# A change to a kernel

A Trainium2 kernel in Tile for eight cores. Each change is traced through the code before it is run; then its result is given, and at the end why.

## The inputs

From the reference program:

~~~python
kernel_name = 'mk_macaron_d1_jaxref_r8_f65872'
~~~

The reference program's inputs, by name, type and shape, before any split over the cores:

~~~text
L0_attn_x: bfloat16 [16, 256, 128]
L0_attn_context: bfloat16 [2, 256, 96]
L0_attn_Wq: bfloat16 [128, 1024]
L0_attn_Wk: bfloat16 [96, 1024]
L0_attn_Wv: bfloat16 [96, 1024]
L0_attn_Wout: bfloat16 [1024, 128]
L0_attn_bout: bfloat16 [128]
L0_ffn_gate_w: bfloat16 [8, 128]
L0_ffn_gate_b: bfloat16 [8]
L0_ffn_expert_bias: bfloat16 [8]
L0_ffn_w1: bfloat16 [8, 128, 512]
L0_ffn_b1: bfloat16 [8, 512]
L0_ffn_w2: bfloat16 [8, 512, 128]
L0_ffn_b2: bfloat16 [8, 128]
~~~

## The kernel

This version passes the check below.

~~~python
from contextlib import ExitStack
from itertools import islice
from concourse import mybir
import concourse.masks as masks
F32 = mybir.dt.float32
BF16 = mybir.dt.bfloat16
I32 = mybir.dt.int32
ALU = mybir.AluOpType
ACT = mybir.ActivationFunctionType
AX = mybir.AxisListType
P = 128
D = 128
NCH = 4
NE = 8
NFF = 4
H = 8
NK = 4
C = 96
LOGIT_SCALE = 1.5 * (128 ** -0.5)
GROUPS = [(0, 1), (2, 3)]
VST = 130
SAFE = (64.0 / 1.5) ** 2
PIECES = [(0, 1), (2,), (3,)]
CAP = 96
FLAG = 2
F16 = mybir.dt.float16
GV = 512 + NK * VST
CORES = ("core_a", "core_b", "hbm")
def input_shard_spec():
    return {
        "L0_attn_x": (CORES, None, None),
        "L0_attn_Wq": (None, CORES),
        "L0_attn_Wk": (None, CORES),
        "L0_attn_Wv": (None, CORES),
        "L0_attn_Wout": (CORES, None),
    }
def kernel(tc, ins, outs):
    nc = tc.nc
    g = lambda k: ins[k][tuple(slice(None) for _ in ins[k].shape)]
    out = outs[0]
    with ExitStack() as st:
        cp = st.enter_context(tc.sbuf_pool(name="const", bufs=1))
        wk = st.enter_context(tc.sbuf_pool(name="work", bufs=2))
        ps = st.enter_context(tc.psum_pool(name="ps", bufs=1))
        def big(shape, dt=F32):
            return ps.tile(shape, dt, name="big", tag="big", bufs=4)
        def yt(shape, dt=F32):
            return ps.tile(shape, dt, name="yt", tag="yt", bufs=2)
        def sm(shape, dt=F32):
            return ps.tile(shape, dt, name="sm", tag="sm", bufs=2)
        x_sb = cp.tile([P, NCH, D], BF16, name="x_sb")
        xv = g("L0_attn_x").flatten_outer_dims().rearrange("(p c) d -> p c d", c=NCH)
        nc.sync.dma_start(out=x_sb[:], in_=xv)
        w1s = cp.tile([P, NE, 512], BF16, name="w1s")
        w1 = cp.tile([P, NE, 512], BF16, name="w1")
        w2 = cp.tile([P, NE, NFF, D], BF16, name="w2")
        def load_w1(e, n):
            nc.sync.dma_start(out=w1s[:, e:e + n, :], in_=g("L0_ffn_w1")[e:e + n].rearrange("e d f -> d e f"))
        def load_w2(e, n):
            nc.sync.dma_start(out=w2[:, e:e + n], in_=g("L0_ffn_w2")[e:e + n].rearrange("e (p j) d -> p e j d", j=NFF))
        zer = cp.tile([P, P], BF16, name="zer")
        nc.vector.memset(zer[:], 0.0)
        gw = cp.tile([NE, D], BF16, name="gw")
        nc.scalar.dma_start(out=gw[:], in_=g("L0_ffn_gate_w"))
        gb = cp.tile([P, 2, NE], BF16, name="gb")
        ctx_n = cp.tile([P, NK, C], BF16, name="ctx_n")
        idb = cp.tile([P, P], BF16, name="idb")
        masks.make_identity(nc, idb[:])
        b1z = cp.tile([P, 512], BF16, name="b1z")
        nc.vector.memset(b1z[:], 0.0)
        nc.scalar.dma_start(out=b1z[0:NE, :], in_=g("L0_ffn_b1"))
        wv = cp.tile([C, D], BF16, name="wv")
        wo = cp.tile([P, D], BF16, name="wo")
        wkk = cp.tile([C, D], BF16, name="wkk")
        wq = cp.tile([P, D], BF16, name="wq")
        b1r = cp.tile([P, NE - 2, 512], BF16, name="b1r")
        nc.gpsimd.memset(b1r[:], 0.0)
        load_w1(0, 2)
        nc.sync.dma_start(out=ctx_n[:], in_=g("L0_attn_context").flatten_outer_dims().rearrange("(p k) c -> p k c", k=NK))
        nc.sync.dma_start(out=wq[:], in_=g("L0_attn_Wq"))
        nc.sync.dma_start(out=wkk[:], in_=g("L0_attn_Wk"))
        nc.sync.dma_start(out=wv[:], in_=g("L0_attn_Wv"))
        load_w1(2, 2)
        nc.sync.dma_start(out=wo[:], in_=g("L0_attn_Wout"))
        nc.sync.dma_start(out=b1r[0:1, :, :], in_=g("L0_ffn_b1")[None, 2:NE, :])
        load_w2(0, 2)
        load_w2(2, 2)
        load_w1(4, 4)
        load_w2(4, 4)
        b2 = cp.tile([NE, D], BF16, name="b2")
        nc.sync.dma_start(out=b2[:], in_=g("L0_ffn_b2"))
        b2r = cp.tile([P, NE, D], BF16, name="b2r")
        nc.sync.dma_start(out=b2r[:], in_=g("L0_ffn_b2")[None, :, :].broadcast_to([P, NE, D]))
        bo = cp.tile([P, D], BF16, name="bo")
        nc.sync.dma_start(out=bo[:], in_=g("L0_attn_bout")[None, :].broadcast_to([P, D]))
        ones = cp.tile([P, P], BF16, name="ones")
        nc.vector.memset(ones[:], 1.0)
        eps = cp.tile([P, 1], F32, name="eps")
        nc.vector.memset(eps[:], 1e-5)
        pre = cp.tile([P, 4], BF16, name="pre")
        nc.scalar.activation(pre[:], ones[:, 0:4], ACT.Sqrt)
        mhalf = cp.tile([P, NCH], F32, name="mhalf")
        nc.vector.memset(mhalf[:], -0.5)
        gv = cp.tile([P, GV], BF16, name="gv")
        nc.gpsimd.dma_start(out=gb[:, 0, :], in_=g("L0_ffn_gate_b")[None, :].broadcast_to([P, NE]))
        nc.gpsimd.dma_start(out=gb[:, 1, :], in_=g("L0_ffn_expert_bias")[None, :].broadcast_to([P, NE]))
        rank = cp.tile([P, NCH, NE], F32, name="rank")
        tri = cp.tile([P, P], BF16, name="tri")
        ecb = cp.tile([P, NE], BF16, name="ecb")
        iot = cp.tile([P, NE * CAP], F16, name="iot")
        jcol = cp.tile([P, NE], F32, name="jcol")
        idh = cp.tile([P, P], F16, name="idh")
        oneh = cp.tile([P, P], F16, name="oneh")
        def route_consts():
            nc.gpsimd.iota(iot[:], pattern=[[1, NE * CAP]], base=0, channel_multiplier=0, allow_small_or_imprecise_dtypes=True)
            masks.make_upper_triangular(nc, tri[:], val=1.0, diag=False)
            nc.gpsimd.iota(jcol[:], pattern=[[CAP, NE]], base=0, channel_multiplier=0, allow_small_or_imprecise_dtypes=True)
            nc.gpsimd.tensor_scalar(ecb[:], jcol[:], 1.0 / P, None, ALU.mult)
        def more_consts():
            nc.gpsimd.tensor_copy(idh[:], idb[:])
            nc.gpsimd.tensor_copy(id32[:], idb[:])
            nc.gpsimd.tensor_copy(gwT32[:], gwT[:])
            nc.gpsimd.memset(oneh[:], 1.0)
            nc.gpsimd.iota(jcol[:], pattern=[[CAP, NE]], base=0, channel_multiplier=1, allow_small_or_imprecise_dtypes=True)
            nc.gpsimd.memset(gv[:, 512:].rearrange("p (k v) -> p k v", v=VST)[:, :, 128:130], 1.0)
        cmax = cp.tile([P, 3], F32, name="cmax")
        csum = cp.tile([P, 3], F32, name="csum")
        lg1 = cp.tile([P, NCH, NE], F32, name="lg1")
        amat = cp.tile([P, P], BF16, name="amat")
        ez = cp.tile([P, 4, P], BF16, name="ez")
        nc.vector.memset(ez[:], 0.0)
        gb32 = cp.tile([P, NE], F32, name="gb32")
        gwT = cp.tile([P, NE], BF16, name="gwT")
        gwT32 = cp.tile([P, NE], F32, name="gwT32")
        id32 = cp.tile([P, P], F32, name="id32")
        sgw = cp.tile([P, NE], F32, name="sgw")
        every = cp.tile([P, 8, GV], BF16, name="every")
        def fold_w1(e):
            f_p = big([P, 512])
            nc.tensor.matmul(f_p[:], amat[:], w1s[:, e, :], start=True, stop=e >= 2)
            if e < 2:
                nc.tensor.matmul(f_p[:], ez[:, e, :], b1z[:], start=False, stop=True)
                nc.scalar.copy(w1[:, e, :], f_p[:])
            else:
                nc.vector.tensor_tensor(w1[:, e, :], f_p[:], b1r[:, e - 2, :], ALU.add)
        ms4 = cp.tile([P, NCH, NE], F32, name="ms4")
        micro = []
        def tick():
            if micro and next(micro[0], micro) is micro:
                micro.clear()
        class Phase:
            pass
        def norm_stats(S, mv, rs, mid=None):
            n, cs, x = S.n, S.cs, S.x
            stats = wk.tile([P, n, 6], F32, name="stats")
            for i, c in enumerate(cs):
                nc.vector.bn_stats(stats[:, i, :], x[:, c, :])
            if mid is not None:
                mid()
            for i, c in enumerate(cs):
                nc.vector.bn_aggr(mv[:, i, :], stats[:, i, :])
            ve = wk.tile([P, n], F32, name="ve")
            if n == NCH:
                nc.scalar.activation(ve[:], mv[:, :, 1], ACT.Sqrt, bias=eps[:])
                nc.vector.tensor_tensor(ms4[:], sgw[:, None, :].broadcast_to([P, n, NE]), mv[:, :, 0:1].broadcast_to([P, n, NE]), ALU.mult)
                nc.vector.reciprocal(rs, ve[:])
                S.mv, S.rs = mv, rs
                return
            nc.vector.tensor_scalar(ve[:], mv[:, :, 1], 1e-5, None, ALU.add)
            nc.gpsimd.tensor_tensor(rs, ve[:], mhalf[:, 0:n], ALU.pow)
            S.mv, S.rs = mv, rs
        def norm_rows(S, one=False, eng=nc.vector):
            n, cs, x, mv, rs = S.n, S.cs, S.x, S.mv, S.rs
            f = 1 if one else 0
            if S.hi is None:
                S.hi = wk.tile([P, n, D], BF16, name="hi")
                if one:
                    nc.gpsimd.memset(S.hi[:, :, 0:1], 1.0)
            for i, c in enumerate(cs):
                eng.tensor_scalar(S.hi[:, i, f:], x[:, c, f:], mv[:, i, 0:1], rs[:, i:i + 1], ALU.subtract, ALU.mult)
        def act_rows(S, nmr):
            for i, c in enumerate(S.cs):
                nc.scalar.activation(S.hi[:, i, 1:], S.x[:, c, 1:], ACT.Identity, bias=nmr[:, i:i + 1], scale=S.rs[:, i:i + 1])
        def norm_T(S):
            n = S.n
            t_p = sm([P, n * P], BF16)
            for i in range(n):
                nc.tensor.transpose(t_p[:, i * P:(i + 1) * P], S.hi[:, i, :], idb[:])
            S.t_p = t_p
        def norm_hiT(S):
            S.hiT = wk.tile([P, S.n * P], BF16, name="hiT")
            nc.vector.tensor_copy(S.hiT[:], S.t_p[:])
        def norm_steps(S, one=False):
            S.hi = None
            mv = wk.tile([P, S.n, 2], F32, name="mv")
            rs = wk.tile([P, S.n], F32, name="rs")
            norm_stats(S, mv, rs[:])
            yield
            norm_rows(S, one=one)
            yield
            norm_T(S)
            norm_hiT(S)
            yield
        def gate_steps(S, low):
            n, cs, x = S.n, S.cs, S.x
            a = slice(cs[0], cs[-1] + 1)
            sh = [P, n, NE]
            T = lambda name, shape=sh, dt=F32: wk.tile(shape, dt, name=f"{name}{n}")
            src = [x[:, c, :] for c in cs]
            dt, idt, gwt = (F32, id32, gwT32) if low else (BF16, idb, gwT)
            t_p = sm([P, n * P], dt)
            for i, r in enumerate(src):
                nc.tensor.transpose(t_p[:, i * P:(i + 1) * P], r, idt[:])
            xT = T("xT", [P, n * P], dt)
            if S is TA:
                nc.vector.tensor_copy(xT[:], t_p[:])
            else:
                nc.scalar.copy(xT[:], t_p[:])
            yield
            lg_p = sm(sh)
            for i in range(n):
                nc.tensor.matmul(lg_p[:, i, :], xT[:, i * P:(i + 1) * P], gwt[:], start=True, stop=True)
            yield
            mv, rs = S.mv, S.rs
            ms = ms4
            if n != NCH:
                ms = T("ms")
                nc.vector.tensor_tensor(ms[:], sgw[:, None, :].broadcast_to(sh), mv[:, :, 0:1].broadcast_to(sh), ALU.mult)
            l0 = T("l0")
            nc.vector.tensor_tensor(l0[:], lg_p[:], ms[:], ALU.subtract)
            yield
            S.lg = lg1 if n == NCH else T("lg")
            if n == NCH:
                l1 = T("l1")
                nc.vector.tensor_tensor(l1[:], l0[:], rs[:, :, None].broadcast_to(sh), ALU.mult)
                nc.vector.tensor_tensor(S.lg[:], l1[:], gb32[:, None, :].broadcast_to(sh), ALU.add)
            else:
                for i in range(n):
                    nc.vector.scalar_tensor_tensor(S.lg[:, i, :], l0[:, i, :], rs[:, i:i + 1], gb32[:], ALU.mult, ALU.add)
            yield
            mx = T("mx", [P, n])
            nc.vector.tensor_reduce(mx[:], S.lg[:], op=ALU.max, axis=AX.X)
            yield
            S.oh = T("oh", sh, BF16)
            nc.vector.tensor_tensor(S.oh[:], S.lg[:], mx[:, :, None].broadcast_to(sh), ALU.is_ge)
            yield
        def route_steps(S, r):
            n, oh = S.n, S.oh
            sh = [P, n, NE]
            T = lambda name, shape=sh, dt=F32: wk.tile(shape, dt, name=f"{name}{n}")
            pos = sm(sh)
            nc.tensor.matmul(pos[:], ones[:], ecb[:, None, :].broadcast_to(sh), start=True, stop=False)
            nc.tensor.matmul(pos[:, 1::2, :], ones[:], oh[:, 0::2, :], start=False, stop=False)
            nc.tensor.matmul(pos[:], tri[:], oh[:], start=False, stop=True)
            ct = (yt if n == NCH else sm)([P, n // 2, NE])
            nc.tensor.matmul(ct[:], ones[:], oh[:, 0::2, :], start=True, stop=False)
            nc.tensor.matmul(ct[:], ones[:], oh[:, 1::2, :], start=False, stop=True)
            yield
            p1 = T("p1")
            nc.vector.tensor_tensor(p1[:], pos[:], oh[:], ALU.mult)
            yield
            sl = T("sl", [P, n])
            nc.vector.tensor_reduce(sl[:], p1[:], op=ALU.add, axis=AX.X)
            yield
            S.pd = T("pd", [P, n, NE * CAP], BF16)
            for i in range(n):
                nc.vector.tensor_scalar(S.pd[:, i, :], iot[:], sl[:, i:i + 1], None, ALU.is_equal)
                yield
            nc.vector.tensor_reduce(cmax[:, r:r + 1], ct[:], op=ALU.max, axis=AX.XY)
            nc.vector.tensor_reduce(csum[:, r:r + 1], ct[:], op=ALU.add, axis=AX.XY)
            yield
            dg = T("dg", [P, n, P], F16)
            for i in range(n):
                nc.gpsimd.tensor_scalar(dg[:, i, :], idh[:], sl[:, i:i + 1], None, ALU.mult)
            yield
            sr_p = sm([P, n * P])
            nc.tensor.matmul(sr_p[:], oneh[:], dg[:].rearrange("p n t -> p (n t)"), start=True, stop=True)
            sr = T("sr", [P, n * P], F16)
            nc.scalar.copy(sr[:], sr_p[:])
            yield
            S.pc = T("pc", [P, NE, n * P], BF16)
            for e in range(NE):
                nc.vector.tensor_scalar(S.pc[:, e, :], sr[:], jcol[:, e:e + 1], None, ALU.is_equal)
                yield
        class Sparse:
            def __init__(self, R, i0, S, acc, dst):
                self.R, self.i0, self.S, self.acc, self.dst = R, i0, S, acc, dst
                self.xg, self.hs, self.ys = {}, {}, {}
            def disp(self, q):
                xg_p = big([P, 4, CAP])
                for i in range(2):
                    nc.tensor.matmul(xg_p[:].rearrange("p e s -> p (e s)"), self.S.hi[:, i, :], self.R.pd[:, self.i0 + i, q * 4 * CAP:(q + 1) * 4 * CAP], start=i == 0, stop=i == 1)
                xg = self.xg[q] = wk.tile([P, 4, CAP], BF16, name="xg", bufs=4)
                nc.scalar.copy(xg[:], xg_p[:])
            def head(self, e):
                hs = self.hs[e] = wk.tile([P, NFF, CAP], BF16, name="hs", bufs=4)
                h_p = big([P, NFF, CAP])
                for j in range(NFF):
                    nc.tensor.matmul(h_p[:, j, :], w1[:, e, :].rearrange("d (p j) -> d j p", j=NFF)[:, j, :], self.xg[e // 4][:, e % 4, :], start=True, stop=True)
                nc.scalar.activation(hs[:], h_p[:], ACT.Relu)
            def tail(self, e):
                q, k = divmod(e, 2)
                if k == 0:
                    self.y_p = yt([P, 2, D])
                hs = self.hs.pop(e)
                for j in range(NFF):
                    nc.tensor.matmul(self.y_p[:CAP, k, :], hs[:, j, :], w2[:, e, j, :], start=j == 0, stop=j == NFF - 1)
                if k == 1:
                    ys = self.ys[q] = wk.tile([P, 2, D], BF16, name="ys", bufs=8)
                    nc.vector.tensor_tensor(ys[:CAP], self.y_p[:CAP], b2r[:CAP, q * 2:(q + 1) * 2, :], ALU.add)
            def comb(self, i):
                c_p = big([P, D])
                t = self.i0 + i
                for e in range(NE):
                    nc.tensor.matmul(c_p[:], self.R.pc[:CAP, e, t * P:(t + 1) * P], self.ys[e // 2][:CAP, e % 2, :], start=e == 0, stop=e == NE - 1)
                c = self.S.cs[i]
                nc.vector.scalar_tensor_tensor(self.dst(i), c_p[:], 0.5, self.S.x[:, c, :], ALU.mult, ALU.add)
        def ffn_setup(x, cs):
            S = Phase()
            S.x, S.cs, S.n = x, cs, len(cs)
            return S
        def onehot_T(S):
            N = S.n * P
            ot_p = sm([NE, N], BF16)
            for i in range(S.n):
                nc.tensor.transpose(ot_p[:, i * P:(i + 1) * P], S.ohb[:, i, :], idb[:])
            S.ohT = wk.tile([NE, N], BF16, name="ohT")
            nc.scalar.copy(S.ohT[:], ot_p[:])
        def add_b2(S, acc, first):
            b_p = sm([P, S.n, D])
            for i in range(S.n):
                nc.tensor.matmul(b_p[:, i, :], S.ohT[:, i * P:(i + 1) * P], b2[:], start=True, stop=True)
            if len(first) == S.n:
                a = slice(S.cs[0], S.cs[-1] + 1)
                nc.vector.tensor_tensor(acc[:, a, :], acc[:, a, :], b_p[:], ALU.add)
                return
            for i, c in enumerate(S.cs):
                src = acc if i in first else S.x
                nc.vector.tensor_tensor(acc[:, c, :], src[:, c, :], b_p[:, i, :], ALU.add)
        def ffn_main(S, acc, idx, dst=None, first=False, bias=(3, 5)):
            n = len(idx)
            N = n * P
            per = 512 // N
            tok = slice(idx[0] * P, (idx[-1] + 1) * P)
            def head(e):
                hs = wk.tile([P, NFF, N], BF16, name=f"hs{n}", bufs=3 if n > 1 else 4)
                for jj in range(0, NFF, per):
                    h_p = big([P, per, N])
                    for j in range(jj, jj + per):
                        nc.tensor.matmul(h_p[:, j - jj, :], w1[:, e, :].rearrange("d (p j) -> d j p", j=NFF)[:, j, :], S.hiT[:, tok], start=True, stop=True)
                    nc.scalar.activation(hs[:, jj:jj + per, :], h_p[:], ACT.Relu)
                return hs
            def tail(e, hs):
                y_p = yt([P, n, D])
                for i in range(n):
                    for j in range(NFF):
                        nc.tensor.matmul(y_p[:, i, :], hs[:, j, i * P:(i + 1) * P], w2[:, e, j, :], start=(j == 0), stop=(j == NFF - 1))
                for i, k in enumerate(idx):
                    c = S.cs[k]
                    src = S.x if first and e == 0 else acc
                    to = dst[:, i * D:(i + 1) * D] if (dst is not None and e == NE - 1) else acc[:, c, :]
                    nc.vector.scalar_tensor_tensor(to, y_p[:, i, :], S.ohh[:, k, e:e + 1], src[:, c, :], ALU.mult, ALU.add)
                if first and e == bias[0]:
                    onehot_T(S)
                if first and e == bias[1]:
                    add_b2(S, acc, idx)
            return head, tail
        def attn_phase(x, cs, acc):
            S = Phase()
            S.x, S.cs, S.n, S.acc = x, cs, len(cs), acc
            n, N = S.n, S.n * P
            def pro():
                a = slice(cs[0], cs[-1] + 1)
                yield from norm_steps(S)
                nc.gpsimd.tensor_tensor(acc[:, a, :], x[:, a, :], bo[:, None, :].broadcast_to([P, n, D]), ALU.add)
                yield
            def head(h):
                ex = wk.tile([P, NK, N], BF16, name="ex", bufs=3)
                for kk in range(0, NK, 2):
                    s_p = big([P, 2, N])
                    for k in (kk, kk + 1):
                        nc.tensor.matmul(s_p[:, k - kk, :], every[:, h, k * P:(k + 1) * P], S.hiT[:], start=True, stop=True)
                    nc.scalar.activation(ex[:, kk:kk + 2, :], s_p[:], ACT.Exp, scale=LOGIT_SCALE)
                return ex
            def tail(h, ex):
                o_p = yt([P, n, 256])
                for i in range(n):
                    for k in range(NK):
                        nc.tensor.matmul(o_p[:, i, 0:129], ex[:, k, i * P:(i + 1) * P], every[:, h, 512 + k * VST:512 + k * VST + 129], start=(k == 0), stop=(k == NK - 1))
                tick()
                rc = wk.tile([P, n, 1], F32, name="rc")
                nc.vector.reciprocal(rc[:], o_p[:, :, 128:129])
                tick()
                for i, c in enumerate(cs):
                    nc.vector.scalar_tensor_tensor(acc[:, c, :], o_p[:, i, 0:128], rc[:, i, :], acc[:, c, :], ALU.mult, ALU.add)
                    tick()
            return pro(), (head, tail)
        safe = cp.tile([P, 1], F32, name="safe")
        ctxT = cp.tile([C, NK * P], BF16, name="ctxT")
        wT = cp.tile([P, P + 2 * C], BF16, name="wT")
        qv = cp.tile([C, 2, P], BF16, name="qv")
        sq = cp.tile([P, 512], BF16, name="sq")
        def prep():
            t_p = sm([C, NK, P], BF16)
            for k in range(NK):
                nc.tensor.transpose(t_p[:, k, :], ctx_n[:, k, :], idb[:])
            nc.scalar.copy(ctxT[:], t_p[:].rearrange("c k p -> c (k p)"))
            yield
            t_p = sm([P, P + 2 * C], BF16)
            nc.tensor.transpose(t_p[:, 0:P], wq[:], idb[:])
            nc.tensor.transpose(t_p[:, P:P + C], wkk[:], idb[:C, :C])
            nc.tensor.transpose(t_p[:, P + C:], wv[:], idb[:C, :C])
            nc.scalar.copy(wT[:], t_p[:])
            yield
            m_p = sm([C, 2, P])
            nc.tensor.matmul(m_p[:, 0, :], wT[:, P:P + C], wT[:, 0:P], start=True, stop=True)
            nc.tensor.matmul(m_p[:, 1, :], wT[:, P + C:], wo[:], start=True, stop=True)
            nc.scalar.copy(qv[:], m_p[:])
            yield
            gg_p = big([P, 512])
            nc.tensor.matmul(gg_p[:], qv[:, 0, :], ctxT[:], start=True, stop=True)
            nc.scalar.copy(gv[:, 0:512], gg_p[:])
            vo_p = big([P, NK, D])
            for k in range(NK):
                nc.tensor.matmul(vo_p[:, k, :], ctxT[:, k * P:(k + 1) * P], qv[:, 1, :], start=True, stop=True)
            nc.scalar.copy(gv[:, 512:].rearrange("p (k v) -> p k v", v=VST)[:, :, 0:128], vo_p[:])
            yield
            with tc.collective(replica_groups=[list(range(8))], shared_outs=[every[:]], sems=1) as cc:
                (recv,) = cc.sems
                cc.remote_dma_broadcast_einops(every[:], gv[:], remote_sem=recv, repeat="R p f -> S p R f")
                cc.wait_inc(recv, 16, acquire=[every[:]])
            nc.gpsimd.tensor_tensor(sq[:], gv[:, 0:512], gv[:, 0:512], ALU.mult)
            yield
            n_p = big([P, 512])
            nc.tensor.matmul(n_p[:], ones[:], sq[:], start=True, stop=True)
            nm = cp.tile([P, 1], F32, name="nm")
            nc.vector.tensor_reduce(nm[:], n_p[:], op=ALU.max, axis=AX.X)
            nc.vector.tensor_scalar(safe[:], nm[:], SAFE, None, ALU.is_le)
            yield
        NG = len(GROUPS)
        x1 = [cp.tile([P, NCH, D], F32, name=f"x1_{i}") for i in range(NG)]
        x2 = [cp.tile([P, NCH, D], F32, name=f"x2_{i}") for i in range(NG)]
        x3 = [cp.tile([P, NCH, D], F32, name=f"x3_{i}") for i in range(NG)]
        width = [len(cs) * D + FLAG * (i == 0) for i, cs in enumerate(PIECES)]
        mine = [cp.tile([P, w], BF16, name=f"mine_{i}") for i, w in enumerate(width)]
        fulls = [cp.tile([P, 8, width[0]], BF16, name="full_a"), cp.tile([P, 8, 2 * D], BF16, name="full_b")]
        full = [fulls[0][:], fulls[1][:, :, 0:D], fulls[1][:, :, D:]]
        SA, SB = (ffn_setup(x_sb, cs) for cs in GROUPS)
        TA, TB = (ffn_setup(x2[i], cs) for i, cs in enumerate(GROUPS))
        attn = [attn_phase(x1[i], cs, x2[i]) for i, cs in enumerate(GROUPS)]
        S4 = ffn_setup(x_sb, (0, 1, 2, 3))
        def out_rows(c):
            j = [i for i, cs in enumerate(PIECES) if c in cs][0]
            k = c - PIECES[j][0]
            return mine[j][:, k * D:(k + 1) * D]
        F1 = [Sparse(S4, 2 * i, S, x1[i], lambda j, i=i: x1[i][:, 2 * i + j, :]) for i, S in enumerate((SA, SB))]
        F2 = [Sparse(S, 0, S, x3[i], lambda j, i=i: out_rows(2 * i + j)) for i, S in enumerate((TA, TB))]
        def sparse_pro(S, r):
            S.hi = None
            mv = wk.tile([P, S.n, 2], F32, name="mv")
            rs = wk.tile([P, S.n], F32, name="rs")
            gate = gate_steps(S, True)
            norm_stats(S, mv, rs[:])
            norm_rows(S, one=True, eng=nc.gpsimd)
            yield
            next(gate)
            yield
            yield from gate
            yield from route_steps(S, r)
        def advance(gen, k=1):
            for _ in range(k):
                if next(gen, StopIteration) is StopIteration:
                    return
        def exhaust(gen):
            for _ in gen:
                pass
        def chain(*gs):
            for x in gs:
                yield from x
        E = mybir.EngineType
        wup = big([P, P])
        def warm(k):
            for _ in range(k):
                nc.tensor.matmul(wup[:], zer[:], zer[:], start=True, stop=True)
        pr = prep()
        mv4 = cp.tile([P, NCH, 2], F32, name="mv4")
        rs4 = cp.tile([P, NCH], F32, name="rs4")
        S4.mv, S4.rs = mv4, rs4
        for i, S in enumerate((SA, SB)):
            S.mv, S.rs = mv4[:, 2 * i:2 * i + 2, :], rs4[:, 2 * i:2 * i + 2]
        for S in (SA, SB):
            S.hi = wk.tile([P, S.n, D], BF16, name="hi")
            nc.vector.memset(S.hi[:, :, 0:1], 1.0)
        gate = gate_steps(S4, False)
        def start():
            route_consts()
            nc.vector.tensor_copy(amat[:], idb[:])
            nc.vector.tensor_copy(ez[:, :, 0], idb[:, 0:4])
            nc.vector.memset(amat[0:1, :], -1.0)
            nc.vector.memset(amat[0:1, 0:1], 0.0)
            warm(19)
            g_p = yt([P, NE], BF16)
            nc.tensor.transpose(g_p[:], gw[:], idb[:NE, :NE])
            nc.scalar.copy(gwT[:], g_p[:])
            next(gate)
            s_p = yt([P, NE])
            nc.tensor.matmul(s_p[:], ones[:], gwT[:], start=True, stop=True)
            norm_stats(S4, mv4, rs4[:], lambda: nc.vector.tensor_copy(sgw[:], s_p[:]))
            norm_rows(SB, one=True, eng=nc.gpsimd)
            more_consts()
            nc.gpsimd.iota(rank[:], pattern=[[0, NCH], [-1, NE]], base=NE, channel_multiplier=0, allow_small_or_imprecise_dtypes=True)
            nc.vector.tensor_tensor(gb32[:], gb[:, 0, :], gb[:, 1, :], ALU.add)
            warm(5)
            next(gate)
            nc.vector.scalar_tensor_tensor(nmr[:], mv4[:, :, 0], -1.0, rs4[:], ALU.mult, ALU.mult)
            act_rows(SA, nmr[:, 0:2])
            fold_w1(0)
            fold_w1(1)
            advance(gate, 4)
            advance(route, 5)
            next(pr)
            F1[0].disp(0)
            F1[0].disp(1)
            fold_w1(2)
            next(pr)
            fold_w1(3)
            advance(route, 4)
            next(pr)
        nmr = cp.tile([P, NCH], F32, name="nmr")
        route = route_steps(S4, 0)
        fills = {}
        def at(u, gen, k=1):
            fills.setdefault(u, []).append((gen, k))
        def once(f, *a):
            f(*a)
            yield
        pending = []
        def run(u):
            for gen, k in fills.get(u, ()):
                advance(gen, k)
        pending = []
        def flush():
            while pending:
                t, a = pending.pop(0)
                t(*a)
        def unit(name, lag, head, tail, k):
            r = head(k)
            pending.append((tail, (k,) if r is None else (k, r)))
            run(f"{name}{k}m")
            while len(pending) > lag:
                t, a = pending.pop(0)
                t(*a)
            while micro:
                tick()
            run(f"{name}{k}")
        def ffn_units(F, name, lag=2):
            for e in range(NE):
                unit(name, lag, F.head, F.tail, e)
        def attn_units(m, name):
            for h in range(H):
                unit(name, 1, *m, h)
        pros = [a[0] for a in attn]
        rt = [sparse_pro(S, 1 + i) for i, S in enumerate((TA, TB))]
        for e in range(4, NE):
            at(f"F1A{e - 4}", once(fold_w1, e))
        at("F1A0", pr)
        at("F1A1", pr)
        at("F1A1", route)
        at("F1A3", route, 4)
        at("F1A5", route, 9)
        for e in (0, 1):
            at(f"F1A{6 + e}", once(F1[1].disp, e))
        for c in (0, 1):
            at("F1B2", once(F1[0].comb, c))
        for u, k in (("F1B2", 1), ("F1B5", 1), ("F1B.", 9)):
            at(u, pros[0], k)
        for c in (0, 1):
            at("F1B.", once(F1[1].comb, c))
        for u in (1, 3, 5, 6):
            at(f"AA{u}", pros[1])
        at("AA2", pr, 9)
        def short(gen, k):
            micro.append(islice(gen, k))
            yield
        def weave(*gens):
            gens = list(gens)
            while gens:
                for x in list(gens):
                    if next(x, gens) is gens:
                        gens.remove(x)
            yield
        a, b = rt
        at("AB0", a)
        at("AB1m", a)
        at("AB2m", a)
        at("AB2m", short(a, 4))
        at("AB4m", a)
        at("AB4m", short(a, 4))
        at("AB5m", a, 2)
        for q in (0, 1):
            at("AB6m", once(F2[0].disp, q))
        at("AB7m", a)
        at("AB.", b)
        at("F2A2", b)
        at("F2A2", a, 3)
        at("F2A3", b)
        at("F2A3", weave(islice(b, 4), islice(a, 5)))
        at("F2A6", b)
        at("F2A6", weave(islice(b, 4)))
        at("F2A.", once(F2[0].comb, 0))
        for q in (0, 1):
            at("F2A.", once(F2[1].disp, q))
        at("F2A.", once(F2[0].comb, 1))
        at("F2B0", b, 2)
        def flag():
            m = cp.tile([P, 1], F32, name="cmx")
            nc.vector.tensor_reduce(m[:], cmax[:], op=ALU.max, axis=AX.X)
            t = cp.tile([P, 1], F32, name="ctot")
            nc.vector.tensor_reduce(t[:], csum[:], op=ALU.add, axis=AX.X)
            nc.vector.tensor_scalar(t[:], t[:], 4.0 * 256, safe[:], ALU.is_equal, ALU.mult)
            nc.vector.tensor_scalar(mine[0][:, 2 * D:], m[:].broadcast_to([P, FLAG]), CAP + 0.5, t[:], ALU.is_le, ALU.mult)
            yield
        at("F2B0", flag())
        at("F2B3", b)
        at("F2B4", b, 4)
        at("F2B6", b, 4)
        with tc.manual_schedule(engines={E.PE, E.DVE, E.Activation, E.Pool}):
            start()
            ffn_units(F1[0], "F1A")
            ffn_units(F1[1], "F1B")
            flush()
            run("F1B.")
            attn_units(attn[0][1], "AA")
            attn_units(attn[1][1], "AB")
            flush()
            run("AB.")
            ffn_units(F2[0], "F2A", 3)
            flush()
            run("F2A.")
            ffn_units(F2[1], "F2B")
            flush()
            for c in (0, 1):
                F2[1].comb(c)
        ov = out[:, :, :].flatten_outer_dims().rearrange("(r p c) d -> p r c d", r=8, p=P)
        with tc.collective(replica_groups=[list(range(8))], shared_outs=[f[:] for f in fulls], sems=len(PIECES)) as cc:
            for i in range(len(PIECES)):
                cc.remote_dma_broadcast_einops(full[i], mine[i][:], remote_sem=cc.sems[i], repeat="R p f -> S p R f")
            for i in range(len(PIECES)):
                cc.wait_inc(cc.sems[i], 16, acquire=[full[i]])
        for i, cs in enumerate(GROUPS):
            nc.sync.dma_start(out=ov[:, :, cs[0]:cs[-1] + 1, :], in_=fulls[i][:, :, 0:2 * D].rearrange("p r (c d) -> p r c d", d=D))
        def attention_with_max(x, cs, acc):
            S = Phase()
            S.x, S.cs, S.n = x, cs, len(cs)
            for _ in norm_steps(S):
                pass
            a = slice(cs[0], cs[-1] + 1)
            nc.gpsimd.tensor_tensor(acc[:, a, :], x[:, a, :], bo[:, None, :].broadcast_to([P, S.n, D]), ALU.add)
            for h in range(H):
                for i, c in enumerate(cs):
                    s_p = big([P, 512])
                    nc.tensor.matmul(s_p[:], S.hiT[:, i * P:(i + 1) * P], every[:, h, 0:512], start=True, stop=True)
                    mx = wk.tile([P, 1], F32, name="amx")
                    nc.vector.tensor_reduce(mx[:], s_p[:], op=ALU.max, axis=AX.X)
                    nb = wk.tile([P, 1], F32, name="anb")
                    nc.vector.tensor_scalar(nb[:], mx[:], -LOGIT_SCALE, None, ALU.mult)
                    ex = wk.tile([P, 512], BF16, name="aex")
                    sums = wk.tile([P, 1], F32, name="asum")
                    nc.scalar.activation(ex[:], s_p[:], ACT.Exp, bias=nb[:], scale=LOGIT_SCALE, accum_out=sums[:])
                    t_p = sm([P, NK, P], BF16)
                    for k in range(NK):
                        nc.tensor.transpose(t_p[:, k, :], ex[:, k * P:(k + 1) * P], idb[:])
                    eT = wk.tile([P, NK, P], BF16, name="aeT")
                    nc.vector.tensor_copy(eT[:], t_p[:])
                    o_p = yt([P, D])
                    for k in range(NK):
                        nc.tensor.matmul(o_p[:], eT[:, k, :], every[:, h, 512 + k * VST:512 + k * VST + 128], start=(k == 0), stop=(k == NK - 1))
                    rc = wk.tile([P, 1], F32, name="arc")
                    nc.vector.reciprocal(rc[:], sums[:])
                    nc.vector.scalar_tensor_tensor(acc[:, c, :], o_p[:], rc[:], acc[:, c, :], ALU.mult, ALU.add)
        def gate_rows(S, lg):
            n = S.n
            T = lambda name, shape, dt=F32: wk.tile(shape, dt, name=f"{name}f")
            mx, wm = T("mx", [P, n]), T("wm", [P, n])
            nc.vector.tensor_reduce(mx[:], lg, op=ALU.max, axis=AX.X)
            wr = T("wr", [P, n, NE])
            for i in range(n):
                nc.vector.scalar_tensor_tensor(wr[:, i, :], lg[:, i, :], mx[:, i:i + 1], rank[:, i, :], ALU.is_ge, ALU.mult)
            nc.vector.tensor_reduce(wm[:], wr[:], op=ALU.max, axis=AX.X)
            S.ohh, S.ohb = T("ohh", [P, n, NE]), T("ohb", [P, n, NE], BF16)
            for i in range(n):
                nc.vector.tensor_scalar(S.ohh[:, i, :], wr[:, i, :], wm[:, i:i + 1], 0.5, ALU.is_equal, ALU.mult)
            nc.vector.tensor_copy(S.ohb[:], S.ohh[:])
        okm = cp.tile([P, 1], F32, name="okm")
        nc.vector.tensor_reduce(okm[:], fulls[0][:, :, 2 * D], op=ALU.min, axis=AX.X)
        okv = cp.tile([P, 1], I32, name="okv")
        nc.vector.tensor_copy(okv[:], okm[:])
        ok = nc.values_load(okv[0:1, 0:1], min_val=0, max_val=1, skip_runtime_bounds_check_because="the result of comparisons")
        with tc.If(ok == 0, preferred_fallthrough_block=False):
            for i, cs in enumerate(GROUPS):
                S = (SA, SB)[i]
                S.hi = None
                norm_rows(S, one=True)
                norm_T(S)
                norm_hiT(S)
                gate_rows(S, lg1[:, cs[0]:cs[-1] + 1, :])
                head, tail = ffn_main(S, x1[i], (0, 1), first=True)
                for e in range(NE):
                    tail(e, head(e))
                attention_with_max(x1[i], cs, x2[i])
                S = ffn_setup(x2[i], cs)
                for _ in norm_steps(S, one=True):
                    pass
                for _ in gate_steps(S, True):
                    pass
                gate_rows(S, S.lg[:])
                for j, piece in enumerate(PIECES):
                    if piece[0] in cs:
                        head, tail = ffn_main(S, x3[i], [cs.index(c) for c in piece], dst=mine[j], first=piece[0] == cs[0])
                        for e in range(NE):
                            tail(e, head(e))
            with tc.collective(replica_groups=[list(range(8))], shared_outs=[f[:] for f in fulls], sems=len(PIECES)) as cc:
                for i in range(len(PIECES)):
                    cc.remote_dma_broadcast_einops(full[i], mine[i][:], remote_sem=cc.sems[i], repeat="R p f -> S p R f")
                for i in range(len(PIECES)):
                    cc.wait_inc(cc.sems[i], 16, acquire=[full[i]])
            for i, cs in enumerate(GROUPS):
                nc.sync.dma_start(out=ov[:, :, cs[0]:cs[-1] + 1, :], in_=fulls[i][:, :, 0:2 * D].rearrange("p r (c d) -> p r c d", d=D))
~~~

## The check

Each version is built for the chip and then run in the instruction-level simulator with its race detector on. The run must end, and the outputs must be finite and agree with the reference within bounds. A version can fail by a data race, a semaphore race, a deadlock, NaN or inf, wrong values, a read of memory that it has not written, or a refusal by the build. The simulator fills memory that was never written with NaN and refuses most reads of bytes that still belong to an earlier tile. Tile gives a tile its slot at its first write; tiles of one tag take their slots in the order in which the code first writes them, while other ready work may be reordered; a deadlock over slots is found when the kernel is built.

## Change 1, to the kernel above

~~~diff
--- before.py
+++ after.py
@@ -73,8 +73,8 @@
         wo = cp.tile([P, D], BF16, name="wo")
         wkk = cp.tile([C, D], BF16, name="wkk")
         wq = cp.tile([P, D], BF16, name="wq")
-        b1r = cp.tile([P, NE - 2, 512], BF16, name="b1r")
-        nc.gpsimd.memset(b1r[:], 0.0)
+        b1r = [cp.tile([P, n, 512], BF16, name=f"b1r{n}") for n in (2, 4)]
+        nc.vector.memset(b1r[0][:], 0.0)
         load_w1(0, 2)
         nc.sync.dma_start(out=ctx_n[:], in_=g("L0_attn_context").flatten_outer_dims().rearrange("(p k) c -> p k c", k=NK))
         nc.sync.dma_start(out=wq[:], in_=g("L0_attn_Wq"))
@@ -82,11 +82,25 @@
         nc.sync.dma_start(out=wv[:], in_=g("L0_attn_Wv"))
         load_w1(2, 2)
         nc.sync.dma_start(out=wo[:], in_=g("L0_attn_Wout"))
-        nc.sync.dma_start(out=b1r[0:1, :, :], in_=g("L0_ffn_b1")[None, 2:NE, :])
+        nc.sync.dma_start(out=b1r[0][0:1, :, :], in_=g("L0_ffn_b1")[None, 2:4, :])
         load_w2(0, 2)
         load_w2(2, 2)
         load_w1(4, 4)
         load_w2(4, 4)
+        nc.gpsimd.dma_start(out=gb[:, 0, :], in_=g("L0_ffn_gate_b")[None, :].broadcast_to([P, NE]))
+        nc.gpsimd.dma_start(out=gb[:, 1, :], in_=g("L0_ffn_expert_bias")[None, :].broadcast_to([P, NE]))
+        tri = cp.tile([P, P], BF16, name="tri")
+        ecb = cp.tile([P, NE], BF16, name="ecb")
+        iot = cp.tile([P, NE * CAP], F16, name="iot")
+        jcol = cp.tile([P, NE], F32, name="jcol")
+        idh = cp.tile([P, P], F16, name="idh")
+        oneh = cp.tile([P, P], F16, name="oneh")
+        nc.gpsimd.iota(iot[:], pattern=[[1, NE * CAP]], base=0, channel_multiplier=0, allow_small_or_imprecise_dtypes=True)
+        masks.make_upper_triangular(nc, tri[:], val=1.0, diag=False)
+        nc.gpsimd.iota(jcol[:], pattern=[[CAP, NE]], base=0, channel_multiplier=0, allow_small_or_imprecise_dtypes=True)
+        nc.gpsimd.tensor_scalar(ecb[:], jcol[:], 1.0 / P, None, ALU.mult)
+        nc.gpsimd.memset(b1r[1][:], 0.0)
+        nc.sync.dma_start(out=b1r[1][0:1, :, :], in_=g("L0_ffn_b1")[None, 4:NE, :])
         b2 = cp.tile([NE, D], BF16, name="b2")
         nc.sync.dma_start(out=b2[:], in_=g("L0_ffn_b2"))
         b2r = cp.tile([P, NE, D], BF16, name="b2r")
@@ -102,20 +116,7 @@
         mhalf = cp.tile([P, NCH], F32, name="mhalf")
         nc.vector.memset(mhalf[:], -0.5)
         gv = cp.tile([P, GV], BF16, name="gv")
-        nc.gpsimd.dma_start(out=gb[:, 0, :], in_=g("L0_ffn_gate_b")[None, :].broadcast_to([P, NE]))
-        nc.gpsimd.dma_start(out=gb[:, 1, :], in_=g("L0_ffn_expert_bias")[None, :].broadcast_to([P, NE]))
         rank = cp.tile([P, NCH, NE], F32, name="rank")
-        tri = cp.tile([P, P], BF16, name="tri")
-        ecb = cp.tile([P, NE], BF16, name="ecb")
-        iot = cp.tile([P, NE * CAP], F16, name="iot")
-        jcol = cp.tile([P, NE], F32, name="jcol")
-        idh = cp.tile([P, P], F16, name="idh")
-        oneh = cp.tile([P, P], F16, name="oneh")
-        def route_consts():
-            nc.gpsimd.iota(iot[:], pattern=[[1, NE * CAP]], base=0, channel_multiplier=0, allow_small_or_imprecise_dtypes=True)
-            masks.make_upper_triangular(nc, tri[:], val=1.0, diag=False)
-            nc.gpsimd.iota(jcol[:], pattern=[[CAP, NE]], base=0, channel_multiplier=0, allow_small_or_imprecise_dtypes=True)
-            nc.gpsimd.tensor_scalar(ecb[:], jcol[:], 1.0 / P, None, ALU.mult)
         def more_consts():
             nc.gpsimd.tensor_copy(idh[:], idb[:])
             nc.gpsimd.tensor_copy(id32[:], idb[:])
@@ -123,8 +124,8 @@
             nc.gpsimd.memset(oneh[:], 1.0)
             nc.gpsimd.iota(jcol[:], pattern=[[CAP, NE]], base=0, channel_multiplier=1, allow_small_or_imprecise_dtypes=True)
             nc.gpsimd.memset(gv[:, 512:].rearrange("p (k v) -> p k v", v=VST)[:, :, 128:130], 1.0)
-        cmax = cp.tile([P, 3], F32, name="cmax")
-        csum = cp.tile([P, 3], F32, name="csum")
+        cmax = cp.tile([P, 4], F32, name="cmax")
+        csum = cp.tile([P, 4], F32, name="csum")
         lg1 = cp.tile([P, NCH, NE], F32, name="lg1")
         amat = cp.tile([P, P], BF16, name="amat")
         ez = cp.tile([P, 4, P], BF16, name="ez")
@@ -142,33 +143,27 @@
                 nc.tensor.matmul(f_p[:], ez[:, e, :], b1z[:], start=False, stop=True)
                 nc.scalar.copy(w1[:, e, :], f_p[:])
             else:
-                nc.vector.tensor_tensor(w1[:, e, :], f_p[:], b1r[:, e - 2, :], ALU.add)
-        ms4 = cp.tile([P, NCH, NE], F32, name="ms4")
+                nc.vector.tensor_tensor(w1[:, e, :], f_p[:], b1r[e // 4][:, e % 4 if e >= 4 else e - 2, :], ALU.add)
         micro = []
         def tick():
             if micro and next(micro[0], micro) is micro:
                 micro.clear()
         class Phase:
             pass
-        def norm_stats(S, mv, rs, mid=None):
+        def norm_stats(S, mv, rs):
             n, cs, x = S.n, S.cs, S.x
             stats = wk.tile([P, n, 6], F32, name="stats")
             for i, c in enumerate(cs):
                 nc.vector.bn_stats(stats[:, i, :], x[:, c, :])
-            if mid is not None:
-                mid()
             for i, c in enumerate(cs):
                 nc.vector.bn_aggr(mv[:, i, :], stats[:, i, :])
+            S.mv, S.rs = mv, rs
             ve = wk.tile([P, n], F32, name="ve")
-            if n == NCH:
+            if S is SA or S is SB:
                 nc.scalar.activation(ve[:], mv[:, :, 1], ACT.Sqrt, bias=eps[:])
-                nc.vector.tensor_tensor(ms4[:], sgw[:, None, :].broadcast_to([P, n, NE]), mv[:, :, 0:1].broadcast_to([P, n, NE]), ALU.mult)
-                nc.vector.reciprocal(rs, ve[:])
-                S.mv, S.rs = mv, rs
-                return
+                return ve
             nc.vector.tensor_scalar(ve[:], mv[:, :, 1], 1e-5, None, ALU.add)
             nc.gpsimd.tensor_tensor(rs, ve[:], mhalf[:, 0:n], ALU.pow)
-            S.mv, S.rs = mv, rs
         def norm_rows(S, one=False, eng=nc.vector):
             n, cs, x, mv, rs = S.n, S.cs, S.x, S.mv, S.rs
             f = 1 if one else 0
@@ -222,27 +217,23 @@
                 nc.tensor.matmul(lg_p[:, i, :], xT[:, i * P:(i + 1) * P], gwt[:], start=True, stop=True)
             yield
             mv, rs = S.mv, S.rs
-            ms = ms4
-            if n != NCH:
-                ms = T("ms")
-                nc.vector.tensor_tensor(ms[:], sgw[:, None, :].broadcast_to(sh), mv[:, :, 0:1].broadcast_to(sh), ALU.mult)
+            ms = T("ms")
+            nc.vector.tensor_tensor(ms[:], sgw[:, None, :].broadcast_to(sh), mv[:, :, 0:1].broadcast_to(sh), ALU.mult)
             l0 = T("l0")
             nc.vector.tensor_tensor(l0[:], lg_p[:], ms[:], ALU.subtract)
             yield
-            S.lg = lg1 if n == NCH else T("lg")
-            if n == NCH:
-                l1 = T("l1")
-                nc.vector.tensor_tensor(l1[:], l0[:], rs[:, :, None].broadcast_to(sh), ALU.mult)
-                nc.vector.tensor_tensor(S.lg[:], l1[:], gb32[:, None, :].broadcast_to(sh), ALU.add)
+            if low:
+                S.lg = T("lg")[:]
             else:
-                for i in range(n):
-                    nc.vector.scalar_tensor_tensor(S.lg[:, i, :], l0[:, i, :], rs[:, i:i + 1], gb32[:], ALU.mult, ALU.add)
+                S.lg = lg1[:, a, :]
+            for i in range(n):
+                nc.vector.scalar_tensor_tensor(S.lg[:, i, :], l0[:, i, :], rs[:, i:i + 1], gb32[:], ALU.mult, ALU.add)
             yield
             mx = T("mx", [P, n])
-            nc.vector.tensor_reduce(mx[:], S.lg[:], op=ALU.max, axis=AX.X)
+            nc.vector.tensor_reduce(mx[:], S.lg, op=ALU.max, axis=AX.X)
             yield
             S.oh = T("oh", sh, BF16)
-            nc.vector.tensor_tensor(S.oh[:], S.lg[:], mx[:, :, None].broadcast_to(sh), ALU.is_ge)
+            nc.vector.tensor_tensor(S.oh[:], S.lg, mx[:, :, None].broadcast_to(sh), ALU.is_ge)
             yield
         def route_steps(S, r):
             n, oh = S.n, S.oh
@@ -252,7 +243,7 @@
             nc.tensor.matmul(pos[:], ones[:], ecb[:, None, :].broadcast_to(sh), start=True, stop=False)
             nc.tensor.matmul(pos[:, 1::2, :], ones[:], oh[:, 0::2, :], start=False, stop=False)
             nc.tensor.matmul(pos[:], tri[:], oh[:], start=False, stop=True)
-            ct = (yt if n == NCH else sm)([P, n // 2, NE])
+            ct = (yt if S is SA or S is SB else sm)([P, n // 2, NE])
             nc.tensor.matmul(ct[:], ones[:], oh[:, 0::2, :], start=True, stop=False)
             nc.tensor.matmul(ct[:], ones[:], oh[:, 1::2, :], start=False, stop=True)
             yield
@@ -448,12 +439,11 @@
         SA, SB = (ffn_setup(x_sb, cs) for cs in GROUPS)
         TA, TB = (ffn_setup(x2[i], cs) for i, cs in enumerate(GROUPS))
         attn = [attn_phase(x1[i], cs, x2[i]) for i, cs in enumerate(GROUPS)]
-        S4 = ffn_setup(x_sb, (0, 1, 2, 3))
         def out_rows(c):
             j = [i for i, cs in enumerate(PIECES) if c in cs][0]
             k = c - PIECES[j][0]
             return mine[j][:, k * D:(k + 1) * D]
-        F1 = [Sparse(S4, 2 * i, S, x1[i], lambda j, i=i: x1[i][:, 2 * i + j, :]) for i, S in enumerate((SA, SB))]
+        F1 = [Sparse(S, 0, S, x1[i], lambda j, i=i: x1[i][:, 2 * i + j, :]) for i, S in enumerate((SA, SB))]
         F2 = [Sparse(S, 0, S, x3[i], lambda j, i=i: out_rows(2 * i + j)) for i, S in enumerate((TA, TB))]
         def sparse_pro(S, r):
             S.hi = None
@@ -485,15 +475,28 @@
         pr = prep()
         mv4 = cp.tile([P, NCH, 2], F32, name="mv4")
         rs4 = cp.tile([P, NCH], F32, name="rs4")
-        S4.mv, S4.rs = mv4, rs4
         for i, S in enumerate((SA, SB)):
             S.mv, S.rs = mv4[:, 2 * i:2 * i + 2, :], rs4[:, 2 * i:2 * i + 2]
         for S in (SA, SB):
             S.hi = wk.tile([P, S.n, D], BF16, name="hi")
             nc.vector.memset(S.hi[:, :, 0:1], 1.0)
-        gate = gate_steps(S4, False)
+        nmr = cp.tile([P, NCH], F32, name="nmr")
+        route = [route_steps(S, i) for i, S in enumerate((SA, SB))]
+        def top1(S, gate, mid):
+            j = S.cs[0]
+            ve = norm_stats(S, S.mv, S.rs)
+            yield
+            if mid:
+                mid()
+            next(gate)
+            next(gate)
+            yield
+            nc.vector.reciprocal(S.rs, ve[:])
+            nm = nmr[:, j:j + 2]
+            nc.vector.scalar_tensor_tensor(nm, S.mv[:, :, 0], -1.0, S.rs, ALU.mult, ALU.mult)
+            yield
+            yield from gate
         def start():
-            route_consts()
             nc.vector.tensor_copy(amat[:], idb[:])
             nc.vector.tensor_copy(ez[:, :, 0], idb[:, 0:4])
             nc.vector.memset(amat[0:1, :], -1.0)
@@ -502,32 +505,48 @@
             g_p = yt([P, NE], BF16)
             nc.tensor.transpose(g_p[:], gw[:], idb[:NE, :NE])
             nc.scalar.copy(gwT[:], g_p[:])
-            next(gate)
+            gates = [gate_steps(S, False) for S in (SA, SB)]
+            for gate in gates:
+                next(gate)
             s_p = yt([P, NE])
             nc.tensor.matmul(s_p[:], ones[:], gwT[:], start=True, stop=True)
-            norm_stats(S4, mv4, rs4[:], lambda: nc.vector.tensor_copy(sgw[:], s_p[:]))
+            def consts():
+                nc.vector.tensor_copy(sgw[:], s_p[:])
+                nc.vector.tensor_tensor(gb32[:], gb[:, 0, :], gb[:, 1, :], ALU.add)
+            ta, tb = (top1(S, gate, consts if S is SA else None) for S, gate in zip((SA, SB), gates))
+            next(ta)
+            warm(5)
+            next(ta)
+            next(ta)
+            act_rows(SA, nmr[:, 0:2])
+            fold_w1(0)
+            next(tb)
+            next(ta)
+            next(ta)
+            next(tb)
+            next(ta)
+            ra, rb = route
+            next(ra)
+            fold_w1(1)
+            next(tb)
             norm_rows(SB, one=True, eng=nc.gpsimd)
             more_consts()
             nc.gpsimd.iota(rank[:], pattern=[[0, NCH], [-1, NE]], base=NE, channel_multiplier=0, allow_small_or_imprecise_dtypes=True)
-            nc.vector.tensor_tensor(gb32[:], gb[:, 0, :], gb[:, 1, :], ALU.add)
-            warm(5)
-            next(gate)
-            nc.vector.scalar_tensor_tensor(nmr[:], mv4[:, :, 0], -1.0, rs4[:], ALU.mult, ALU.mult)
-            act_rows(SA, nmr[:, 0:2])
-            fold_w1(0)
-            fold_w1(1)
-            advance(gate, 4)
-            advance(route, 5)
+            next(ra)
+            next(tb)
+            next(ra)
+            next(tb)
+            advance(ra, 2)
             next(pr)
             F1[0].disp(0)
             F1[0].disp(1)
             fold_w1(2)
+            next(tb)
             next(pr)
+            next(rb)
             fold_w1(3)
-            advance(route, 4)
+            advance(rb, 4)
             next(pr)
-        nmr = cp.tile([P, NCH], F32, name="nmr")
-        route = route_steps(S4, 0)
         fills = {}
         def at(u, gen, k=1):
             fills.setdefault(u, []).append((gen, k))
@@ -560,14 +579,20 @@
             for h in range(H):
                 unit(name, 1, *m, h)
         pros = [a[0] for a in attn]
-        rt = [sparse_pro(S, 1 + i) for i, S in enumerate((TA, TB))]
+        rt = [sparse_pro(S, 2 + i) for i, S in enumerate((TA, TB))]
         for e in range(4, NE):
             at(f"F1A{e - 4}", once(fold_w1, e))
         at("F1A0", pr)
         at("F1A1", pr)
-        at("F1A1", route)
-        at("F1A3", route, 4)
-        at("F1A5", route, 9)
+        ra, rb = route
+        at("F1A1", ra, 2)
+        at("F1A3", ra, 4)
+        at("F1A1", rb)
+        at("F1A3", rb)
+        at("F1A5", ra, 5)
+        at("F1A6", rb, 1)
+        for e in (0, 2, 4, 6):
+            at(f"F1B{e}", rb, 2)
         for e in (0, 1):
             at(f"F1A{6 + e}", once(F1[1].disp, e))
         for c in (0, 1):
@@ -713,7 +738,7 @@
                     pass
                 for _ in gate_steps(S, True):
                     pass
-                gate_rows(S, S.lg[:])
+                gate_rows(S, S.lg)
                 for j, piece in enumerate(PIECES):
                     if piece[0] in cs:
                         head, tail = ffn_main(S, x3[i], [cs.index(c) for c in piece], dst=mine[j], first=piece[0] == cs[0])
~~~

### Trace

1. Hunks, in diff order.
 - `b1r` becomes two const tiles, `b1r2` and `b1r4`. The first is cleared by VectorE.
 - The `b1r` load splits into `[None, 2:4, :]` and `[None, 4:NE, :]`. The `gb` loads and the `iot`, `tri`, `jcol`, `ecb` instructions move out of `route_consts` to before the manual block, and `b1r[1]` is cleared by GpSimd.
 - `cmax` and `csum` widen to four columns.
 - `fold_w1` takes a new index into `b1r`. `ms4` goes.
 - `norm_stats` loses `mid` and returns `ve` for SA and SB.
 - `gate_steps` always makes `ms`. `S.lg` becomes an access pattern.
 - `ct` uses tag `yt` for SA and SB.
 - `S4` goes; F1 uses `Sparse(S, 0, S, ...)`.
 - `top1` and a new interleaving in `start` replace the four-chunk gate.
 - Fills are respread, `rt` uses columns `2 + i`, and the fallback passes `S.lg`.

2. `b1r` indices. e=2 gives `b1r[0][:, 0]`, e=3 gives `[:, 1]`, e=4 gives `b1r[1][:, 0]`, e=7 gives `[:, 3]`. The loads put bias rows 2..3 and 4..7 in those places, on partition 0, over a clear of all 128 partitions. `amat` row 0 is zero in column 0 and -1 elsewhere, as before, and the fold adds the same bias. Each tile has its own name in a pool of bufs=1, so neither clear waits for the other. The add still has one PSUM input and one SBUF input. Closed.

3. Is `jcol` overwritten before `ecb` reads it? The order in code is iota (multiplier 0), `tensor_scalar(ecb...)`, and later the iota of `more_consts` with multiplier 1. Tile tracks the write after read. `pc` reads `jcol` only in F1A3 and later, after `more_consts`. `idh` and `oneh` are also written in `more_consts`, and their first reads (`dg`, `sr_p`) come at F1A1 and F1A3. `gb` is loaded before `gb32` adds it in `consts`. Closed.

4. Statistics. `next(ta)` runs `bn_stats`, `bn_aggr` into `mv4[:, 0:2, :]`, and `Sqrt` into `ve`. The second `next(ta)` copies `sgw` from `s_p`, adds `gb32`, then steps the gate twice: `lg_p` matmuls, then `ms` and `l0`. The third writes `rs4[:, 0:2]` by reciprocal and `nmr[:, 0:2]`. Only then does `act_rows(SA, nmr[:, 0:2])` read both. The gate's `lg` step reads `rs` on the fourth step, after its write. For SB, `norm_rows(SB, ...)` on GpSimd follows the third `next(tb)`, which wrote `rs4[:, 2:4]`. `S.hi` column 0 is set before `start`. No unwritten read.

5. Do the generator counts reach every step? `top1` has six yields: stats, l0, rs, lg, mx, oh. The calls on `ta` before `ra, rb = route` number 3 + 2 + 1 = 6, so `SA.oh` exists when `next(ra)` runs `n, oh = S.n, S.oh`. The calls on `tb`: one after `fold_w1(0)`, one between the `ta` calls, one after `fold_w1(1)`, two between the `ra` steps, one after `fold_w1(2)`, also six. `next(rb)` comes after the sixth. Closed.

6. Route counts. The yields of n=2 are pos, p1, sl, pd0, pd1, cmax, dg, sr, pc0..pc7, sixteen in all.
 - `ra` takes 1+1+1+2 = 5 in `start`, so `SA.pd` is complete before `F1[0].disp(0)`. F1A1 takes 2 (cmax, dg), F1A3 takes 4 (sr, pc0..2), F1A5 takes 5 (pc3..7). Sum 16, before `F1[0].comb` at F1B2.
 - `rb` takes 1 + 4 = 5 in `start`, so `SB.pd` is complete before `F1[1].disp` at F1A6. F1A1 gives cmax, F1A3 dg, F1A6 sr, then F1B0, 2, 4, 6 take two `pc` each: eight. The last is at F1B6, and `F1[1].comb` runs at "F1B.". Complete.

7. Slots of `yt`, bufs=2. The writes run `g_p`, `s_p`, `ct` of SA, `ct` of SB, then `y_p`. `ct` of SA needs the release of `g_p`, done by the copy to `gwT`; `ct` of SB needs that of `s_p`, done by the copy to `sgw`. Both `ct` tiles are then held together, taking both slots. Would `y_p` of `tail(0)` wait on a read issued behind it on VectorE? With lag 2, `pending` has 1 entry at F1A0, 2 at F1A1, 3 at F1A2, so `tail(0)` is emitted in unit F1A2. The fills of F1A1 include `ra, 2` and `rb`, which emit both pairs of cmax and csum reductions earlier. Both slots are free by then, and no cycle forms.

8. Slots of `sm`, bufs=2. In order: t_p of SA, t_p of SB, lg_p of SA, lg_p of SB, pos of SA, prep t_p, prep second t_p, pos of SB, m_p. It is enough for each that the tile two before it and all before that are gone. For lg_p of SA that takes the SA copy to `xT`; for lg_p of SB the SB copy. For pos of SA it takes `l0` of SA, and for prep's t_p `l0` of SB, both emitted earlier. For the second prep t_p it takes p1 of SA, the first `next(ra)` after `more_consts`. For pos of SB it takes the `ctxT` copy, and for m_p the `wT` copy. Every releasing reader precedes its waiter in code.

9. Cross-engine cycle under manual order? PE: t_p pair, s_p, warm, lg_p SA, fold 0, lg_p SB, pos SA. ACT: `gwT`, both `xT`, sqrt SA, two activations, `w1` copy 0, sqrt SB. DVE: bn SA, `sgw`, `gb32`, `l0` SA, rs SA, bn SB, lg SA, mx SA, `l0` SB, oh SA. Each edge goes back to an earlier emission; sqrt SB waits on bn SB, and pos SA on oh SA. All edges follow code order, so no cycle exists.

10. Shared work tags. SA and SB now use `pd2`, `pc2`, `oh2`, `xT2` along with TA and TB, two slots each. TA's `pd` waits for `F1[0].disp`, TA's `pc` for `F1[0].comb` at F1B2, TB's `pc` for `F1[1].comb` at "F1B."; all these are emitted before the A and B attention fills that need them. `xT2` holds BF16 for SA and SB and F32 for TA and TB; a tag takes the largest size. The `pd4` and `pc4` tiles are gone, so space falls.

11. Flag. Each `csum` column counts 256, and four make 1024 = `4.0 * 256`. Columns 0, 1 come from `route`, 2, 3 from `rt`, so all four are written before `flag()` at F2B0, whose preceding `b, 2` is unchanged. In the old four-chunk route the pair counts and `pos[:, 1::2]` also worked per pair, so slots keep the same numbers, and `i0 = 0` matches the two-chunk `pd` and `pc`.

12. Fallback. `gate_rows(S, lg1[:, cs...])` reads rows written by both gates; `gate_rows(S, S.lg)` gets an access pattern, which `lg[:, i, :]` slices. `S.mv` and `S.rs` lie in the const tiles `mv4` and `rs4`. No name `S4`, `ms4` or `route_consts` remains in use.

13. PSUM bits. `lg_p` uses start=True in disjoint columns, each a complete product; the Trainium skill's PSUM page says first_mm clears bits, not data, so the earlier chunk's values remain. The accumulating `pos` and `ct` groups lie in separate tiles, hence separate banks. Closed.

14. Weighing. No fault was found. The riskiest new access is the first `y_p` with both `yt` slots held by the two `ct` tiles; `at("F1A1", rb)` together with `at("F1A1", ra, 2)` closes it. A pass is forecast.

Verdict before the run: it passes the check (chance of passing: 90 in 100).

### Result

The version passed the check.

## Why change 1 passed

A near version deadlocked:

~~~text
concourse.bass_interp.DeadlockException: Deadlock detected!
Tile sm_362 (needed by I-363, InstMatmult from kernel.py::247) is waiting for a slot of tag 'sm' (without tag= or offset=, a tile's tag is its name) of pool 'ps' (bufs=2); all of that tag's slots are held by sm_303, sm_358.
If the tiles on a line above must be live at the same time, raise bufs= for their tag or give some of them another tag.
Core 0, ins I-364, InstMatmult from kernel.py::248 deadlocked waiting for instruction I-363, InstMatmult from kernel.py::247 to start in instruction I-364
[cut]
~~~

From that version to this one:

~~~diff
--- before.py
+++ after.py
@@ -244,5 +244,5 @@
             nc.tensor.matmul(pos[:, 1::2, :], ones[:], oh[:, 0::2, :], start=False, stop=False)
             nc.tensor.matmul(pos[:], tri[:], oh[:], start=False, stop=True)
-            ct = sm([P, n // 2, NE])
+            ct = (yt if S is SA or S is SB else sm)([P, n // 2, NE])
             nc.tensor.matmul(ct[:], ones[:], oh[:, 0::2, :], start=True, stop=False)
             nc.tensor.matmul(ct[:], ones[:], oh[:, 1::2, :], start=False, stop=True)
@@ -588,5 +588,6 @@
         at("F1A1", ra, 2)
         at("F1A3", ra, 4)
-        at("F1A3", rb, 2)
+        at("F1A1", rb)
+        at("F1A3", rb)
         at("F1A5", ra, 5)
         at("F1A6", rb, 1)
~~~

The place most likely to break is `ct`, now allocated twice in `start()`, in the first `next(ra)` and in `next(rb)`. Its readers, the `cmax` and `csum` reductions, come only in the F1 fills.

In the near version `ct = sm(...)`. The deadlocked matmuls I-363 and I-364 are its two lines. Every other earlier `sm` tile has its reader emitted before `next(rb)`, so the holders are the `pos` of SB (sm_358: three matmuls, then sm_362) and the `ct` of SA (sm_303), still unread.

`pos` is released by `p1`, but `start()` puts `fold_w1(3)` between `next(rb)` and `advance(rb, 4)`. Its add on VectorE waits for its matmul, which stands on PE behind the stuck `ct`; `p1` stands on VectorE behind that add. The reduction that would release SA's `ct` is later still.

Here `ct = (yt if S is SA or S is SB else sm)(...)` takes both `ct` tiles off `sm`. `g_p` and `s_p` are read earlier, by the copies to `gwT` and `sgw`, so both `yt` slots are free. With lag 2 the first `y_p` comes in F1A2; `at("F1A1", ra, 2)` and `at("F1A1", rb)` emit both reductions before it.

The rule is the message's: a tile waits for a slot while all slots of its tag are held. The order is the code's manual schedule.

The trace in hindsight. The forecast was right. Steps 7 and 8 decided it: they list the tiles of `yt` and `sm` in order and find each releasing reader emitted before its waiter. They do not name `fold_w1(3)`, the add that closes the near version's cycle.

Step 1 is wrong that the `gb` loads move out of `route_consts`: they stood outside it, already before the manual block, and only move earlier.

Step 10 is false in "emitted before the A and B attention fills that need them": counted by yields, TA's `pc` is built in F2A2 and F2A3, TB's `pd` in F2A6 and TB's `pc` in F2B4 and F2B6; none is an attention fill. The releases still precede them.

The pass settles the slot doubts of steps 7 to 10, for a deadlock over slots is found when the kernel is built.

To carry over. When one routing generator under a manual schedule is split into two interleaved ones, list every PSUM tile of each tag in first-write order and check that its last reader is emitted before the tile that needs its slot, counting instructions of other work placed between them on the same engine.
